# A change to a kernel

A Trainium2 kernel in raw Bass. Each change is traced through the code before it is run; then its result is given, and at the end why.

## The inputs

From the reference program:

~~~python
kernel_name = 'mk_macaron_d2_jaxref_r8_d0eea1'
~~~

The reference program's inputs, by name, type and shape:

~~~text
L0_attn_hidden_states: float32 [16, 512, 128]
L0_attn_Wq: float32 [128, 128]
L0_attn_bq: float32 [128]
L0_attn_Wk: float32 [128, 128]
L0_attn_bk: float32 [128]
L0_attn_Wv: float32 [128, 128]
L0_attn_bv: float32 [128]
L0_attn_Wo: float32 [128, 128]
L0_attn_bo: float32 [128]
L0_attn_ln_w: float32 [128]
L0_attn_ln_b: float32 [128]
L0_ffn_W: float32 [128, 128]
L0_ffn_b: float32 [128]
L0_ffn_V_r: float32 [128, 32]
L0_ffn_C: float32 [128, 32]
L1_attn_Wq: float32 [128, 128]
L1_attn_bq: float32 [128]
L1_attn_Wk: float32 [128, 128]
L1_attn_bk: float32 [128]
L1_attn_Wv: float32 [128, 128]
L1_attn_bv: float32 [128]
L1_attn_Wo: float32 [128, 128]
L1_attn_bo: float32 [128]
L1_attn_src_blocks: int32 [3]
L1_attn_tgt_blocks: int32 [3]
L1_ffn_gate_w: float32 [8, 128]
L1_ffn_w1: float32 [8, 128, 128]
L1_ffn_w2: float32 [8, 128, 128]
L1_ffn_w3: float32 [8, 128, 128]
L1_ffn_w1s: float32 [1, 128, 128]
L1_ffn_w2s: float32 [1, 128, 128]
L1_ffn_w3s: float32 [1, 128, 128]
~~~

## The kernel

This version passes the check below. Parts that the changes do not touch are left out, as marked.

~~~python
from contextlib import ExitStack
import numpy as np
import concourse.bass as bass
from concourse import mybir
F32 = mybir.dt.float32
F32R = mybir.dt.float32r
I32 = mybir.dt.int32
U32 = mybir.dt.uint32
ALU = mybir.AluOpType
ACT = mybir.ActivationFunctionType
AX_X = mybir.AxisListType.X
P = 128
NB = 16
S = 512
TC = S // P
NH = 16
HD = P // NH
NG = 4
ROWS = 32
NE = 8
PAIRS = 5
MASK_BLOCK = 64
NJ = S // MASK_BLOCK
TOKENS_OF_BLOCK = MASK_BLOCK // NH
EPS = 1e-5
RSQRT_GUESS = float(0x5F3759DF)
B_RING = 0
RING = 3
B_THIRD = 3
B_UT = 4
B_TP = 5
B_SIDE = 6
ADD0 = 3 * HD
def signals(nc, ctx, prefix, names):
    return {n: ctx.enter_context(nc.semaphore(f"{prefix}_{n}")) for n in names.split()}
W_FIRST = 2 * NG
WINDOWS = 3 * NG
MAX_AT = {2: (0, 0), 3: (0, 1), 4: (0, 2), 5: (0, 3),
          6: (1, 0), 7: (1, 1), 8: (1, 2), 9: (1, 3)}
SLOTS = 16
QUADS = 3
AT_PV, AT_SUMS, AT_TURN, AT_DIVIDE, AT_STATE, AT_QUERY = 1, 2, 4, 5, 7, 8
AT_ROWS_IN, AT_ROWS, AT_ROWS_OUT = 0, 11, 12
SPLIT = 6
LN_STEPS = 4
INV_STEPS = 6
GATE_STEPS = 4
STACK_STEPS = 2
class Side:
    def __init__(self, steps):
        self.steps, self.reached = steps, set()
    def step(self):
        mark = next(self.steps, DONE)
        if mark:
            self.reached.add(mark)
    def slot(self, held):
        if not (held and HOLD in self.reached):
            self.step()
    def run_to(self, mark):
        while not {mark, DONE} & self.reached:
            self.step()
SECOND_MADE, HOLD, DONE = "second made", "hold", "done"
def idle(n):
    for _ in range(n):
        yield
FFN_SIGNALS = "ln_ready xt_psum xt_ready y_ready xb_ready y_added"
MOE_SIGNALS = ("ln_ready xt_psum xt_ready xt_hi_ready xt_split logits_ready shifted exped gates_ready gu_ready tanh_ready "
               "h_ready ht_ready ht_copied down_ready added")
PRE_SIGNALS = ("x1_ready ln_ready xt_psum xt_ready qkv_psum v_ready hi_ready extra_ready dup_ready lo_ready "
               "op_psum op_act op_dve res_ready")
OUT_SIGNALS = "ot_psum ot_ready y_ready"
WIN_SIGNALS = ("st_ready exp_done pv_done ut_copied sm_ready sm_read tp_full tp_read state_ready qt_ready "
               "mx_ready qm_ready o0_ready")
class Plan:
    def __init__(self, parts):
        self.active = [w for w in range(WINDOWS) if ("first" if w < W_FIRST else "second") in parts]
        self.maxes = [w for w in MAX_AT if ("first", "second")[MAX_AT[w][0]] in parts]
        self.ring = []
        for w in range(WINDOWS):
            for u in range(SLOTS):
                if w in self.active:
                    self.ring.append(("st", w, u))
                if w in self.maxes:
                    self.ring.append(("sm", w, u))
        self.place = {unit: i for i, unit in enumerate(self.ring)}
    def rank(self, w):
        return sum(v < w for v in self.active)
    def max_rank(self, w):
        return sum(v < w for v in self.maxes)
    def number(self, unit):
        kind, w, i = unit
        return SLOTS * (self.rank(w) if kind == "st" else self.max_rank(w)) + i
    def bank(self, unit):
        return B_RING + self.place[unit] % RING
    def last_in_bank(self, unit):
        i = self.place[unit]
        return self.ring[i - RING] if i >= RING else None
def build(nc, x, ffn_wT, ffn_vT, ffn_cT, ffn_b, wqkv0, bqkv0, wo0, bo0, lnw, lnb,
          wqkv1, bqkv1, wo1, bo1, src, tgt, gateT, w13, w2, ident, consts, out):
    with ExitStack() as ctx:
        def sb(name, shape, dt=F32):
            return ctx.enter_context(nc.sbuf_tensor(name, shape, dt))
        ps = ctx.enter_context(nc.psum_tensor("ps", [P, 8, 512], F32))
# ... lines 104 to 124 left out
        maskb = sb("maskb", [P, NJ])
        x_next = sb("x_next", [P, TC, P])
        x_a = sb("x_a", [P, TC, P])
        x_b = sb("x_b", [P, TC, P])
        x_c = sb("x_c", [P, TC, P])
        R = sb("R", [P, TC, P])
        xn = sb("xn", [P, TC, P])
        xT = sb("xT", [P, S])
        O = [sb(f"O{i}", [P, TC, P]) for i in range(2)]
        stats = sb("stats", [P, TC, 6])
        mv = sb("mv", [P, TC, 2])
        rs_v = sb("rs_v", [P, P])
        rs_y = sb("rs_y", [P, P])
        rs_t = sb("rs_t", [P, P])
        stack = sb("stack", [P, TC * NH, ROWS])
        qstack = sb("qstack", [P, TC * NG, ROWS])
        extra = sb("extra", [P, 4, NJ])
        kpad = [sb(f"kpad{i}", [P, NH, S], F32R) for i in range(2)]
        qT = [sb(f"qT{i}", [P, NG * S], F32R) for i in range(2)]
        v_sb = [sb(f"v_sb{i}", [P, TC, NH, ROWS]) for i in range(2)]
        vT_all = sb("vT_all", [P, NG * S])
# ... lines 146 to 162 left out
        first = sb("first", [P, TC, NE])
# ... lines 164 to 167 left out
        loaded = ctx.enter_context(nc.semaphore("loaded"))
        zeroed = ctx.enter_context(nc.semaphore("zeroed"))
        prep = ctx.enter_context(nc.semaphore("prep"))
        weff_psum = ctx.enter_context(nc.semaphore("weff_psum"))
# ... lines 172 to 181 left out
        with nc.Block() as setup:
            @setup.sync
            def _(sp):
                for dst, source in loads:
                    sp.dma_start(dst, source).then_inc(loaded, 16)
                sp.wait_ge(loaded, 16 * len(loads))
            @setup.gpsimd
            def _(pool):
                zero = [extra[:], kpad[0][:].bitcast(F32), kpad[1][:].bitcast(F32), v_sb[0][:], qstack[:], mx[:],
                        gate[:], x_next[:], x_a[:], x_b[:], O[0][:], O[1][:]]
                for t in zero:
                    nc.gpsimd.memset(t, 0.0).then_inc(zeroed, 1)
                pool.wait_ge(zeroed, len(zero))
                nc.gpsimd.memset(extra[:, 0, 0:1], 1.0).then_inc(zeroed, 1)
                nc.gpsimd.memset(v_sb[0][:, :, :, HD:HD + 1], 1.0).then_inc(zeroed, 1)
                nc.gpsimd.memset(gate[:, :, NE:NE + 1], 1.0).then_inc(zeroed, 1)
            @setup.tensor
            def _(pe):
                pe.wait_ge(loaded, 16 * len(loads))
                nc.tensor.matmul(ps[:, B_SIDE, 0:P], vT[:], cT[:], start=True, stop=True).then_inc(weff_psum, 1)
            @setup.vector
            def _(dve):
                n = [0]
                def link(ins):
                    n[0] += 1
                    ins.then_inc(prep, 1)
                    dve.wait_ge(prep, n[0])
                dve.wait_ge(loaded, 16 * len(loads))
                dve.wait_ge(weff_psum, 1)
                link(nc.vector.tensor_tensor(weff[:], ps[:, B_SIDE, 0:P], weff[:], ALU.add))
                link(nc.vector.tensor_copy(w13_hi[:], w13_sb))
                link(nc.vector.tensor_tensor(w13_lo[:], w13_sb, w13_hi[:].bitcast(F32), ALU.subtract))
                link(nc.vector.tensor_scalar(weff[:], weff[:], 0.5, None, ALU.mult))
                link(nc.vector.tensor_scalar(bffn[:], bffn[:], 0.5, None, ALU.mult))
                scale = float(HD) ** -0.5
                link(nc.vector.tensor_scalar(wqkv[1][:, 0:P], wqkv[1][:, 0:P], scale, None, ALU.mult))
                link(nc.vector.tensor_scalar(bqkv[1][:, 0:P], bqkv[1][:, 0:P], scale, None, ALU.mult))
                link(nc.vector.tensor_copy(pairs_f[:], pairs_i[:]))
                own = con[:, 3 * NJ:3 * NJ + 1]
                for r in range(3):
                    link(nc.vector.tensor_scalar(hit[:, r, :], con[:, 2 * NJ:3 * NJ], pairs_f[:, 1, r:r + 1], None,
                                                 ALU.is_equal))
                    link(nc.vector.tensor_scalar(pairs_f[:, 0, r:r + 1], pairs_f[:, 0, r:r + 1], own, None,
                                                 ALU.is_equal))
                    link(nc.vector.tensor_scalar(hit[:, r, :], hit[:, r, :], pairs_f[:, 0, r:r + 1], None, ALU.mult))
                    link(nc.vector.tensor_tensor(maskb[:], con[:, 0:NJ] if r == 0 else maskb[:], hit[:, r, :],
                                                 ALU.max))
                link(nc.vector.tensor_scalar(maskb[:], maskb[:], -1.0, 1e9, ALU.add, ALU.mult))
                dve.wait_ge(zeroed, 1)
                link(nc.vector.tensor_copy(extra[:, 2, :], con[:, NJ:2 * NJ]))
                link(nc.vector.tensor_copy(extra[:, 3, :], maskb[:]))
        moved = ctx.enter_context(nc.semaphore("moved"))
        x_loaded = ctx.enter_context(nc.semaphore("x_loaded"))
        stored = ctx.enter_context(nc.semaphore("stored"))
        dve_step = ctx.enter_context(nc.semaphore("dve_step"))
        pool_step = ctx.enter_context(nc.semaphore("pool_step"))
        ffn = [signals(nc, ctx, f"ffn{k}", FFN_SIGNALS) for k in range(2)]
        moe = [signals(nc, ctx, f"moe{k}", MOE_SIGNALS) for k in range(2)]
        pre = [signals(nc, ctx, f"pre{k}", PRE_SIGNALS) for k in range(2)]
        res = [signals(nc, ctx, f"out{k}", OUT_SIGNALS) for k in range(2)]
        win = signals(nc, ctx, "win", WIN_SIGNALS)
        turn_seen = ctx.enter_context(nc.semaphore("turn_seen"))
        turn_begun = ctx.enter_context(nc.semaphore("turn_begun"))
        turn_end = ctx.enter_context(nc.semaphore("turn_end"))
        turn_go = ctx.enter_context(nc.semaphore("turn_go"))
# ... lines 247 to 250 left out
        KINDS = ("kq", "kqv")
        UNITS = [(tc, ep) for tc in range(TC) for ep in range(PAIRS)]
        def experts_of(ep):
            return 2 if ep < PAIRS - 1 else 1
        def unit_bank(n):
            return ps[:, (B_SIDE, B_SIDE + 1, B_THIRD)[n % 3], :]
        def bank_blocks(a, n):
            if a == 0:
                return [stack[:, tc * NH + NG * n:tc * NH + NG * n + NG, :] for tc in range(TC)]
            return [stack[:, NG * c:NG * c + NG, :] for c in range(4 * n, 4 * n + 4)]
        def token_view(a):
            if a == 0:
                return stack[:].rearrange("p (c h) e -> p c h e", c=TC)
            return stack[:].rearrange("p (h c) e -> p c h e", c=TC)
        def all_kinds(a):
            return "".join(NG * k for k in KINDS[a] + "w" * a)
        def copies(a, n, part):
            return all_kinds(a)[n] == "k" or n % 2 == part
        def copied(a, n, part):
            return sum(copies(a, i, part) for i in range(n))
        def operand_copies(a, n, part):
# ... lines 272 to 274 left out
            if kind == "k":
                pairs = []
                for j in range(2 * part, 2 * part + 2):
                    rows = slice(ROWS * j, ROWS * (j + 1))
                    if a == 0:
                        pairs.append((kpad[0][rows, NG * j + g, :], bank[rows, :]))
                    else:
                        dst = kpad[1][rows, NG * j:NG * j + NG, :].rearrange("r h (t c) -> r c (h t)", c=NH)
                        pairs.append((dst[:, 4 * g:4 * g + 4, :], by_four[rows, :, :]))
# ... lines 284 to 286 left out
            if a == 0:
                return [(qT[0][:, g * S:(g + 1) * S], bank)]
            dst = (qT[1] if kind == "q" else vT_all)[:].rearrange("p (x c) -> p c x", c=NH)
            return [(dst[:, 4 * g:4 * g + 4, :], by_four)]
        FULL = frozenset(("next", "first", "second", "last"))
        def turns(eng, turn):
            turn(-1, frozenset(("next",)))
            turn(0, frozenset(("next", "first")))
            turn(1, FULL - {"last"})
            with eng.Fori(2, NB) as b:
                turn(b, FULL)
            turn(NB, frozenset(("second", "last")))
            turn(NB + 1, frozenset(("last",)))
        def run_turn(parts, slot_work, start_second, dense, experts, prelude, output):
            def steps():
                if "second" in parts:
                    yield from experts(0)
                    yield from prelude(1)
                    yield SECOND_MADE
                if "last" in parts:
                    yield from output(1)
                    yield from experts(1)
                if "next" in parts:
                    yield from dense(0)
                if "first" in parts:
                    yield HOLD
                    yield from output(0)
                    yield from dense(1)
                if "next" in parts:
                    yield from prelude(0)
            plan = Plan(parts)
            side = Side(steps())
            for w in range(WINDOWS + 1):
                if w == SPLIT and "second" in parts:
                    side.run_to(SECOND_MADE)
                    start_second()
                for u in range(SLOTS if w < WINDOWS else AT_DIVIDE + 1):
                    slot_work(plan, w, u)
                    if plan.active:
                        side.slot((w, u) <= (W_FIRST, AT_DIVIDE))
            side.run_to(DONE)
        block = ctx.enter_context(nc.Block())
        @block.sync
        def _(sp):
            def turn(b, parts):
                if "next" in parts:
                    sp.dma_start(x_next[:], x_dram[(b + 1) % NB]).then_inc(x_loaded, 16)
                if "last" in parts:
                    sp.wait_ge(moe[1]["added"], len(UNITS))
                    sp.dma_start(out_dram[b - 2], x_c[:]).then_inc(stored, 16)
                    sp.wait_ge(stored, 16)
                sp.wait_ge(turn_end, (b + 2) * 4)
                sp.sem_inc(turn_seen, 1)
                for s in cleared:
                    sp.sem_clear(s)
                sp.sem_inc(turn_go, 1)
            turns(sp, turn)
        @block.tensor
        def _(pe):
            def turn_chunks(source, bank):
                for tc in range(TC):
                    ins = nc.tensor.transpose(ps[:, bank, tc * P:(tc + 1) * P], source[:, tc, :], id_sb[:])
                return ins
            def project(weight, width, bank):
                for tc in range(TC):
                    ins = nc.tensor.matmul(ps[:, bank, tc * width:(tc + 1) * width], xT[:, tc * P:(tc + 1) * P],
                                           weight, start=True, stop=True)
                return ins
            def dense(k):
                s = ffn[k]
                yield from idle(LN_STEPS)
                pe.wait_ge(s["ln_ready"], TC)
                turn_chunks(xn, B_SIDE).then_inc(s["xt_psum"], 1)
                yield
                pe.wait_ge(s["xt_ready"], 1)
                project(weff[:], P, B_SIDE + 1).then_inc(s["y_ready"], 1)
                yield
                yield
            def output(a):
                s = res[a]
                if a == 0:
                    pe.wait_ge(win["o0_ready"], 1)
                    pe.wait_ge(ffn[0]["y_added"], 1)
                turn_chunks(O[a], B_SIDE).then_inc(s["ot_psum"], 1)
                yield
                pe.wait_ge(s["ot_ready"], 1)
                project(wo[a][:], P, B_SIDE + 1).then_inc(s["y_ready"], 1)
                yield
                yield
            def prelude(a):
                s = pre[a]
                yield from idle((1 if a else 2) * LN_STEPS)
                pe.wait_ge(s["ln_ready"], TC)
                turn_chunks(xn, B_SIDE).then_inc(s["xt_psum"], 1)
                yield
                pe.wait_ge(s["xt_ready"], 1)
                for tc in range(TC):
                    if tc >= 2:
                        pe.wait_ge(s["v_ready"], tc - 1)
                    nc.tensor.matmul(ps[:, B_SIDE + tc % 2, 0:3 * P], xT[:, tc * P:(tc + 1) * P], wqkv[a][:],
                                     start=True, stop=True).then_inc(s["qkv_psum"], 1)
                    yield
                yield
                if a == 0:
                    yield from idle(INV_STEPS)
                def fill(n, blocks):
                    if n >= 2:
                        pe.wait_ge(s["op_act"], copied(a, n - 1, 0))
                        pe.wait_ge(s["op_dve"], copied(a, n - 1, 1))
                    for i, t in enumerate(blocks):
                        ins = nc.tensor.transpose(ps[:, B_SIDE + n % 2, i * P:(i + 1) * P], t, id_sb[:])
                    ins.then_inc(s["op_psum"], 1)
                for i, kind in enumerate(KINDS[a]):
                    yield from idle(STACK_STEPS)
                    if kind == "v":
                        pe.wait_ge(s["extra_ready"], i + 1)
                        pe.wait_ge(s["lo_ready"], i + 1)
                    else:
                        pe.wait_ge(s["v_ready"], TC)
                        pe.wait_ge(s["lo_ready"], i + 1)
                        pe.wait_ge(s["dup_ready"], i + 1)
                        pe.wait_ge(s["extra_ready"], i + 1)
                    for n in range(NG):
                        fill(NG * i + n, bank_blocks(a, n))
                        yield
                    yield
                if a == 1:
                    pe.wait_ge(s["op_act"], copied(a, 3 * NG, 0))
                    pe.wait_ge(s["op_dve"], copied(a, 3 * NG, 1))
                    for g in range(NG):
                        fill(3 * NG + g, [vT_all[:, g * S + kc * P:g * S + (kc + 1) * P] for kc in range(TC)])
                        yield
                    yield
                    pe.wait_ge(s["op_act"], copied(1, 4 * NG, 0))
                    pe.wait_ge(s["op_dve"], copied(1, 4 * NG, 1))
            def experts(k):
                s = moe[k]
                yield from idle(LN_STEPS)
                pe.wait_ge(s["ln_ready"], TC)
                turn_chunks(xn, B_SIDE).then_inc(s["xt_psum"], 1)
                yield
                pe.wait_ge(s["xt_ready"], 1)
                project(gate_sb[:], NE, B_SIDE + 1).then_inc(s["logits_ready"], 1)
                yield from idle(2 + GATE_STEPS)
                pe.wait_ge(s["gates_ready"], 1)
                pe.wait_ge(s["xt_split"], 1)
                yield
                for n in range(len(UNITS) + 2):
                    if n >= 2:
                        m = n - 2
                        pe.wait_ge(s["ht_copied"], m + 1)
                        ep = UNITS[m][1]
                        for i in range(experts_of(ep)):
                            ins = nc.tensor.matmul(unit_bank(m)[:, 2 * P:3 * P], hT[m % 2][:, i * P:(i + 1) * P],
                                                   w2_sb[:, 2 * ep + i, :], start=(i == 0),
                                                   stop=(i == experts_of(ep) - 1))
                        ins.then_inc(s["down_ready"], 1)
                    if n < len(UNITS):
                        tc, ep = UNITS[n]
                        cols = 2 * P * experts_of(ep)
                        if n >= 3:
                            pe.wait_ge(s["added"], n - 2)
                        hi, lo = (t[:, tc * P:(tc + 1) * P] for t in (xT_hi, xT_lo))
                        w_hi, w_lo = (t[:, 4 * P * ep:4 * P * ep + cols] for t in (w13_hi, w13_lo))
                        nc.tensor.matmul(unit_bank(n)[:, 0:cols], hi, w_hi, start=True, stop=False)
                        nc.tensor.matmul(unit_bank(n)[:, 0:cols], hi, w_lo, start=False, stop=False)
                        nc.tensor.matmul(unit_bank(n)[:, 0:cols], lo, w_hi,
                                         start=False, stop=True).then_inc(s["gu_ready"], 1)
                    yield
                    if 1 <= n <= len(UNITS):
                        m = n - 1
                        pe.wait_ge(s["h_ready"], m + 1)
                        for i in range(experts_of(UNITS[m][1])):
                            ins = nc.tensor.transpose(unit_bank(m)[:, i * P:(i + 1) * P],
                                                      hb[m % 2][:, i * P:(i + 1) * P], id_sb[:])
                        ins.then_inc(s["ht_ready"], 1)
                    yield
            def tp_fill(plan, blocks):
                if tp_n[0]:
                    pe.wait_ge(win["tp_read"], tp_n[0])
                for i, t in enumerate(blocks):
                    ins = nc.tensor.transpose(ps[:, B_TP, i * P:(i + 1) * P], t, id_sb[:])
                tp_n[0] += 1
                ins.then_inc(win["tp_full"], 1)
            def ring_wait(plan, unit):
                last = plan.last_in_bank(unit)
                if last:
                    pe.wait_ge(win["exp_done" if last[0] == "st" else "sm_read"], plan.number(last) + 1)
            def values(plan, w, kc):
                a, n = int(w >= W_FIRST), TC * plan.rank(w) + kc
                pe.wait_ge(win["exp_done"], NG * (n + 1))
                if kc == 0 and plan.rank(w):
                    pe.wait_ge(win["ut_copied"], plan.rank(w))
                for j in range(NG):
                    ins = nc.tensor.matmul(ps[ROWS * j:ROWS * (j + 1), B_UT, :],
                                           v_sb[a][:, kc, NG * (w % NG) + j, :], probs[:, n % QUADS, j, :],
                                           start=(kc == 0), stop=(kc == TC - 1))
                ins.then_inc(win["pv_done"], 1)
# ... lines 485 to 517 left out
            tp_n = [0]
            def turn(b, parts):
                tp_n[0] = 0
                run_turn(parts, slot_work, lambda: None, dense, experts, prelude, output)
                pe.drain().then_inc(turn_end, 1)
                pe.wait_ge(turn_go, b + 2)
                pe.sem_inc(turn_begun, 1)
            turns(pe, turn)
        @block.scalar
        def _(act):
            def copy_T(s, psum="xt_psum", ready="xt_ready"):
                act.wait_ge(s[psum], 1)
                nc.scalar.activation(xT[:], ps[:, B_SIDE, :], ACT.Copy).then_inc(s[ready], 1)
            def move(dst, source):
                moves[0] += 1
                nc.scalar.activation(dst[:], source[:], ACT.Copy).then_inc(moved, 1)
                act.wait_ge(moved, moves[0])
            def move_to_last():
                if "last" in now[0]:
                    act.wait_ge(stored, 16)
                act.wait_ge(pre[1]["res_ready"], 1)
                move(x_c, x_b)
            def dense(k):
                yield from idle(LN_STEPS)
                copy_T(ffn[k])
                yield
                yield
                yield
            def output(a):
                if a == 0 and "second" in now[0]:
                    move_to_last()
                copy_T(res[a], "ot_psum", "ot_ready")
                yield
                yield
                yield
            def prelude(a):
                s = pre[a]
                yield from idle(LN_STEPS)
                if a == 0 and "first" in now[0]:
                    act.wait_ge(ffn[1]["y_added"], 1)
                    move(x_b, x_a)
                yield from idle(0 if a else LN_STEPS)
                if a == 0:
                    act.wait_ge(s["xt_psum"], 1)
                    nc.scalar.activation(xT[:], ps[:, B_SIDE, :], ACT.Identity, bias=lnb_sb[:],
                                         scale=lnw_sb[:]).then_inc(s["xt_ready"], 1)
                else:
                    copy_T(s)
                yield
                yield from idle(5 if a else 5 + INV_STEPS)
                if a == 0:
                    act.wait_ge(s["res_ready"], 1)
                    move(x_a, x_next)
                for n, kind in enumerate(all_kinds(a)):
                    if n % NG == 0 and kind != "w":
                        yield from idle(STACK_STEPS)
                    if n % NG == 0:
                        yield
                    if copies(a, n, 0):
                        act.wait_ge(s["op_psum"], n + 1)
                        for dst, source in operand_copies(a, n, 0):
                            ins = nc.scalar.activation(dst, source, ACT.Copy)
                        ins.then_inc(s["op_act"], 1)
                    yield
            def experts(k):
                s = moe[k]
                yield from idle(LN_STEPS)
                copy_T(s)
                yield from idle(3)
                act.wait_ge(s["shifted"], 1)
                nc.scalar.activation(el[:], el[:], ACT.Exp).then_inc(s["exped"], 1)
                yield from idle(GATE_STEPS)
                act.wait_ge(s["gates_ready"], 1)
                yield
                for n in range(len(UNITS) + 2):
                    if n < len(UNITS):
                        tc, ep = UNITS[n]
                        act.wait_ge(s["gu_ready"], n + 1)
                        for i in range(experts_of(ep)):
                            e = 2 * ep + i
                            ins = nc.scalar.activation(th[n % 2][:, i * P:(i + 1) * P],
                                                       unit_bank(n)[:, 2 * P * i:2 * P * i + P],
                                                       ACT.Tanh, scale=gate_half[:, tc, e:e + 1])
                        ins.then_inc(s["tanh_ready"], 1)
                    yield
                    if 1 <= n <= len(UNITS):
                        m = n - 1
                        cols = P * experts_of(UNITS[m][1])
                        act.wait_ge(s["ht_ready"], m + 1)
                        nc.scalar.activation(hT[m % 2][:, 0:cols], unit_bank(m)[:, 0:cols],
                                             ACT.Copy).then_inc(s["ht_copied"], 1)
                    yield
            def slot_work(plan, w, u):
                if w in plan.active:
                    n = SLOTS * plan.rank(w) + u
                    quad = n // NG
                    if u % NG == 0 and quad >= QUADS:
                        act.wait_ge(win["pv_done"], quad - QUADS + 1)
                    act.wait_ge(win["st_ready"], n + 1)
                    nc.scalar.activation(probs[:, quad % QUADS, u % NG, :], ps[:, plan.bank(("st", w, u)), :],
                                         ACT.Exp).then_inc(win["exp_done"], 1)
            moves, now = [0], [None]
            def turn(b, parts):
                moves[0], now[0] = 0, parts
                run_turn(parts, slot_work, lambda: None, dense, experts, prelude, output)
                if "second" in parts and "first" not in parts:
                    move_to_last()
                act.drain().then_inc(turn_end, 1)
                act.wait_ge(turn_go, b + 2)
                act.sem_inc(turn_begun, 1)
            turns(act, turn)
        @block.vector
        def _(dve):
            steps = [0]
            def link(ins):
                steps[0] += 1
                ins.then_inc(dve_step, 1)
                dve.wait_ge(dve_step, steps[0])
            def rsqrt(v, y, t):
                link(nc.vector.tensor_scalar(y.bitcast(I32), v.bitcast(I32), -0.5, RSQRT_GUESS, ALU.mult, ALU.add))
                for i in range(3):
                    if i:
                        yield
                    link(nc.vector.scalar_tensor_tensor(out=t, in0=y, scalar=-0.5, in1=y, op0=ALU.mult,
                                                        op1=ALU.mult))
                    link(nc.vector.tensor_tensor(t, t, v, ALU.mult))
                    link(nc.vector.scalar_tensor_tensor(out=y, in0=t, scalar=1.5, in1=y, op0=ALU.add, op1=ALU.mult))
            def layernorm(src_tile, dst_tile, ready, v, y, t):
                for tc in range(TC):
                    ins = nc.vector.bn_stats(stats[:, tc, :], src_tile[:, tc, :])
                link(ins)
                for tc in range(TC):
                    ins = nc.vector.bn_aggr(mv[:, tc, :], stats[:, tc, :])
                link(ins)
                link(nc.vector.tensor_scalar(v, mv[:, :, 1], EPS, None, ALU.add))
                yield
                yield from rsqrt(v, y, t)
                for tc in range(TC):
                    nc.vector.tensor_scalar(dst_tile[:, tc, :], src_tile[:, tc, :], mv[:, tc, 0:1], y[:, tc:tc + 1],
                                            ALU.subtract, ALU.mult).then_inc(ready, 1)
                yield
            rs = (rs_v[:, 0:TC], rs_y[:, 0:TC], rs_t[:, 0:TC])
            def add_output(s, X):
                dve.wait_ge(s["y_ready"], 1)
                link(nc.vector.tensor_tensor(X[:].rearrange("p c d -> p (c d)"), ps[:, B_SIDE + 1, :],
                                             X[:].rearrange("p c d -> p (c d)"), ALU.add))
            def dense(k):
                X = (x_next, x_a)[k]
                if k == 0:
                    dve.wait_ge(x_loaded, 16)
                yield from layernorm(X, xn, ffn[k]["ln_ready"], *rs)
                yield
                yield
                dve.wait_ge(ffn[k]["xb_ready"], 1)
                add_output(ffn[k], X)
                dve.sem_inc(ffn[k]["y_added"], 1)
                yield
            def output(a):
                yield
                yield
                add_output(res[a], (x_a, x_c)[a])
                yield
            def prelude(a):
                s = pre[a]
                X = (x_next, x_b)[a]
                if a == 0:
                    yield from layernorm(X, R, s["x1_ready"], *rs)
                    dve.wait_ge(s["x1_ready"], TC)
                    yield from layernorm(R, xn, s["ln_ready"], *rs)
                else:
                    yield from layernorm(X, xn, s["ln_ready"], *rs)
                yield
                yield
                for tc in range(TC):
                    bank = ps[:, B_SIDE + tc % 2, :]
                    dve.wait_ge(s["qkv_psum"], tc + 1)
                    nc.vector.tensor_tensor(qkv[:, tc, :], bank[:, 0:2 * P], bqkv[a][:, 0:2 * P], ALU.add)
                    dst = v_sb[0][:, tc, :, 0:HD] if a == 0 else \
                        squares[:, tc, 0:P].rearrange("p (h d) -> p h d", d=HD)
                    nc.vector.tensor_tensor(dst, bank[:, 2 * P:3 * P].rearrange("p (h d) -> p h d", d=HD),
# ... lines 698 to 701 left out
                if a == 0:
                    link(nc.vector.tensor_tensor(squares, qkv, qkv, ALU.mult))
                    link(nc.vector.tensor_reduce(rs_v[:].rearrange("p (c h) -> p c h", c=TC),
                                                 squares.rearrange("p c (h d) -> p c h d", d=HD), AX_X, ALU.add))
                    yield
# ... lines 707 to 715 left out
                for n, kind in enumerate(all_kinds(a)):
                    i = n // NG
                    if n % NG == 0 and kind != "w":
                        if i:
                            dve.wait_ge(s["op_psum"], NG * i)
                        if kind == "v":
                            nc.vector.tensor_copy(view[:, :, :, 0:HD], squares[:, :, 0:P].rearrange(
                                "p c (h d) -> p c h d", d=HD)).then_inc(s["lo_ready"], 1)
                        else:
                            off = P if kind == "k" else 0
                            source = qkv[:, :, off:off + P].rearrange("p c (h d) -> p c h d", d=HD)
                            lo = HD if kind == "k" else 2 * HD
                            nc.vector.tensor_copy(view[:, :, :, 0:HD].bitcast(F32R), source).then_inc(s["hi_ready"], 1)
                            dve.wait_ge(s["hi_ready"], i + 1)
                            nc.vector.tensor_tensor(view[:, :, :, lo:lo + HD].bitcast(F32R), source,
                                                    view[:, :, :, 0:HD], ALU.subtract).then_inc(s["lo_ready"], 1)
                        yield from idle(STACK_STEPS)
                    if n % NG == 0:
                        yield
                    if copies(a, n, 1):
                        dve.wait_ge(s["op_psum"], n + 1)
                        for dst, source in operand_copies(a, n, 1):
                            ins = nc.vector.tensor_copy(dst, source)
                        ins.then_inc(s["op_dve"], 1)
                    yield
            def experts(k):
                s = moe[k]
                X = (x_b, x_c)[k]
                yield from layernorm(X, xn, s["ln_ready"], *rs)
                yield
                dve.wait_ge(s["xt_ready"], 1)
                nc.vector.tensor_copy(xT_hi[:], xT[:]).then_inc(s["xt_hi_ready"], 1)
                yield
                dve.wait_ge(s["logits_ready"], 1)
                logits = ps[:, B_SIDE + 1, 0:TC * NE].rearrange("p (c e) -> p c e", e=NE)
                link(nc.vector.tensor_reduce(lmax[:], logits, AX_X, ALU.max))
                nc.vector.tensor_tensor(el[:], logits, lmax[:].unsqueeze(2).to_broadcast([P, TC, NE]),
                                        ALU.subtract).then_inc(s["shifted"], 1)
                yield
                dve.wait_ge(s["xt_hi_ready"], 1)
                nc.vector.tensor_tensor(xT_lo[:], xT[:], xT_hi[:].bitcast(F32), ALU.subtract).then_inc(s["xt_split"], 1)
                yield
                dve.wait_ge(s["exped"], 1)
                link(nc.vector.tensor_reduce(lmax[:], el[:], AX_X, ALU.add))
                link(nc.vector.reciprocal(lmax[:], lmax[:]))
# ... lines 761 to 771 left out
                for tc in range(TC):
                    for i, dst in enumerate((first, second)):
                        ins = nc.vector.tensor_scalar(dst[:, tc, :], numbers, idxf[:, tc, i:i + 1], top[:, tc, i:i + 1],
                                                      ALU.is_equal, ALU.mult)
                link(ins)
                yield
                link(nc.vector.tensor_tensor(gate[:, :, 0:NE], first[:], second[:], ALU.add))
                link(nc.vector.tensor_scalar(gate_half[:], gate[:], 0.5, None, ALU.mult))
                nc.vector.tensor_tensor(gate_sq[:], gate_half[:], gate[:], ALU.mult).then_inc(s["gates_ready"], 1)
                dve.wait_ge(s["gates_ready"], 1)
                yield
                for n in range(len(UNITS) + 2):
                    yield
                    if n >= 2:
                        m = n - 2
                        tc = UNITS[m][0]
                        dve.wait_ge(s["down_ready"], m + 1)
                        if m:
                            dve.wait_ge(s["added"], m)
                        nc.vector.scalar_tensor_tensor(out=X[:, tc, :], in0=unit_bank(m)[:, 2 * P:3 * P], scalar=0.5,
                                                       in1=X[:, tc, :], op0=ALU.mult,
                                                       op1=ALU.add).then_inc(s["added"], 1)
                    if n < len(UNITS):
                        tc, ep = UNITS[n]
                        count = experts_of(ep)
                        gu = unit_bank(n)[:, 0:2 * P * count].rearrange("p (e x) -> p e x", e=count)
                        dve.wait_ge(s["tanh_ready"], n + 1)
                        link(nc.vector.scalar_tensor_tensor(
                            out=th[n % 2][:, 0:P * count].rearrange("p (e x) -> p e x", e=count),
                            in0=th[n % 2][:, 0:P * count].rearrange("p (e x) -> p e x", e=count),
                            scalar=1.0, in1=gu[:, :, 0:P], op0=ALU.add, op1=ALU.mult))
                        for i in range(count):
                            e = 2 * ep + i
                            ins = nc.vector.scalar_tensor_tensor(out=hb[n % 2][:, i * P:(i + 1) * P],
                                                                 in0=th[n % 2][:, i * P:(i + 1) * P],
                                                                 scalar=gate_sq[:, tc, e:e + 1], in1=gu[:, i, P:2 * P],
                                                                 op0=ALU.mult, op1=ALU.mult)
                        ins.then_inc(s["h_ready"], 1)
                    if n == len(UNITS) + 1:
                        dve.wait_ge(s["added"], len(UNITS))
                    yield
            bank_tp = ps[:, B_TP, :].rearrange("p (x e) -> p x e", e=ROWS)
            tp_n = [0]
            def tp_wait():
                tp_n[0] += 1
                dve.wait_ge(win["tp_full"], tp_n[0])
# ... lines 818 to 869 left out
            def start_second():
                dve.wait_ge(pre[1]["op_act"], copied(1, len(all_kinds(1)), 0))
            def turn(b, parts):
                steps[0] = tp_n[0] = 0
                run_turn(parts, slot_work, start_second, dense, experts, prelude, output)
                dve.drain().then_inc(turn_end, 1)
                dve.wait_ge(turn_go, b + 2)
                dve.sem_inc(turn_begun, 1)
            turns(dve, turn)
        @block.gpsimd
        def _(pool):
            def wide(tile):
                return tile[:].unsqueeze(1).to_broadcast([P, TC, P])
            def dense(k):
                yield from idle(LN_STEPS)
                X = (x_next, x_a)[k]
                pool.wait_ge(ffn[k]["ln_ready"], TC)
                nc.gpsimd.tensor_tensor(X[:], X[:], wide(bffn), ALU.add).then_inc(ffn[k]["xb_ready"], 1)
                yield
                yield
                yield
            def output(a):
                yield
                yield
                yield
            def experts(k):
                yield from idle(LN_STEPS + 5 + GATE_STEPS + 2 * (len(UNITS) + 2) - 1)
            def prelude(a):
                s = pre[a]
                X = (x_next, x_b)[a]
                yield from idle((1 if a else 2) * LN_STEPS)
                if a == 0:
                    pool.wait_ge(s["x1_ready"], TC)
                    nc.gpsimd.tensor_tensor(X[:], X[:], R[:], ALU.add).then_inc(pool_step, 1)
                    pool.wait_ge(pool_step, 1)
                else:
                    pool.wait_ge(s["ln_ready"], TC)
                nc.gpsimd.tensor_tensor(X[:], X[:], wide(bo[a]), ALU.add).then_inc(s["res_ready"], 1)
                yield
                yield from idle(5 if a else 5 + INV_STEPS)
                for i, kind in enumerate(KINDS[a]):
                    if i:
                        pool.wait_ge(s["op_psum"], NG * i)
                    if kind == "v":
                        nc.gpsimd.memset(stack[:, :, HD:HD + 1], 1.0).then_inc(s["extra_ready"], 1)
                    else:
                        columns = extra[:, 2 * a + i, :].unsqueeze(1).to_broadcast([P, TC * NH, NJ])
                        nc.gpsimd.tensor_copy(stack[:, :, ADD0:ROWS], columns).then_inc(s["extra_ready"], 1)
                        off = 2 * HD if kind == "k" else HD
                        pool.wait_ge(s["hi_ready"], i + 1)
                        nc.gpsimd.tensor_copy(stack[:, :, off:off + HD], stack[:, :, 0:HD]).then_inc(s["dup_ready"], 1)
                    yield from idle(STACK_STEPS + NG + 1)
                if a == 1:
                    yield from idle(NG + 1)
            def turn(b, parts):
                run_turn(parts, lambda plan, w, u: None, lambda: None, dense, experts, prelude, output)
                pool.drain().then_inc(turn_end, 1)
                pool.wait_ge(turn_go, b + 2)
                pool.sem_inc(turn_begun, 1)
            turns(pool, turn)
def kernel(**inputs):
# ... lines 931 to 933 left out
    def cat(*ws):
        return np.ascontiguousarray(np.concatenate(ws, axis=-1))
# ... lines 936 to 942 left out
    consts = np.concatenate([static, own[:, None] == blocks, np.tile(blocks, (P, 1)), own[:, None]], 1)
# ... lines 944 to 959 left out
    args = {k: nc.dram_tensor(f"in_{k}", v.shape, mybir.dt.from_np(v.dtype), kind="ExternalInput").ap()
            for k, v in arrays.items()}
    shape = arrays["x"].shape
    args["out"] = nc.dram_tensor("out_0", shape, F32, kind="ExternalOutput").ap()
# ... lines 964 to 967 left out
~~~

## The check

Each version is built for the chip and then run in the instruction-level simulator with its race detector on. The run must end, and the outputs must be finite and agree with the reference within bounds. A version can fail by a data race, a semaphore race, a deadlock, NaN or inf, wrong values, a read of memory that it has not written, or a refusal by the build. The simulator fills memory that was never written with NaN and refuses most reads of bytes that still belong to an earlier tile.

## Change 1, to the kernel above

~~~diff
--- before.py
+++ after.py
@@ -64,8 +64,8 @@
     for _ in range(n):
         yield
 FFN_SIGNALS = "ln_ready xt_psum xt_ready y_ready xb_ready y_added"
-MOE_SIGNALS = ("ln_ready xt_psum xt_ready xt_hi_ready xt_split logits_ready shifted exped gates_ready gu_ready tanh_ready "
-               "h_ready ht_ready ht_copied down_ready added")
+MOE_SIGNALS = ("ln_ready xt_psum xt_ready xt_hi_ready xt_split logits_ready shifted exped gates_ready gu_ready "
+               "tanh_ready h_ready ht_ready ht_copied down_ready added")
 PRE_SIGNALS = ("x1_ready ln_ready xt_psum xt_ready qkv_psum v_ready hi_ready extra_ready dup_ready lo_ready "
                "op_psum op_act op_dve res_ready")
 OUT_SIGNALS = "ot_psum ot_ready y_ready"
@@ -133,6 +133,9 @@
         O = [sb(f"O{i}", [P, TC, P]) for i in range(2)]
         stats = sb("stats", [P, TC, 6])
         mv = sb("mv", [P, TC, 2])
+        early_stats = sb("early_stats", [P, TC, 6])
+        early_mv = sb("early_mv", [P, TC, 2])
+        early_rs = sb("early_rs", [P, 3, TC])
         rs_v = sb("rs_v", [P, P])
         rs_y = sb("rs_y", [P, P])
         rs_t = sb("rs_t", [P, P])
@@ -300,20 +303,20 @@
         def run_turn(parts, slot_work, start_second, dense, experts, prelude, output):
             def steps():
                 if "second" in parts:
-                    yield from experts(0)
-                    yield from prelude(1)
+                    yield from experts(0, False)
+                    yield from prelude(1, False)
                     yield SECOND_MADE
                 if "last" in parts:
-                    yield from output(1)
-                    yield from experts(1)
+                    yield from output(1, False)
+                    yield from experts(1, "next" in parts)
                 if "next" in parts:
-                    yield from dense(0)
+                    yield from dense(0, "last" in parts)
                 if "first" in parts:
                     yield HOLD
-                    yield from output(0)
-                    yield from dense(1)
+                    yield from output(0, "next" in parts)
+                    yield from dense(1, False)
                 if "next" in parts:
-                    yield from prelude(0)
+                    yield from prelude(0, "first" in parts)
             plan = Plan(parts)
             side = Side(steps())
             for w in range(WINDOWS + 1):
@@ -352,17 +355,17 @@
                     ins = nc.tensor.matmul(ps[:, bank, tc * width:(tc + 1) * width], xT[:, tc * P:(tc + 1) * P],
                                            weight, start=True, stop=True)
                 return ins
-            def dense(k):
+            def dense(k, early):
                 s = ffn[k]
-                yield from idle(LN_STEPS)
+                yield from idle(0 if early else LN_STEPS)
                 pe.wait_ge(s["ln_ready"], TC)
-                turn_chunks(xn, B_SIDE).then_inc(s["xt_psum"], 1)
+                turn_chunks(R if k == 0 else xn, B_SIDE).then_inc(s["xt_psum"], 1)
                 yield
                 pe.wait_ge(s["xt_ready"], 1)
                 project(weff[:], P, B_SIDE + 1).then_inc(s["y_ready"], 1)
                 yield
                 yield
-            def output(a):
+            def output(a, early):
                 s = res[a]
                 if a == 0:
                     pe.wait_ge(win["o0_ready"], 1)
@@ -373,9 +376,9 @@
                 project(wo[a][:], P, B_SIDE + 1).then_inc(s["y_ready"], 1)
                 yield
                 yield
-            def prelude(a):
+            def prelude(a, early):
                 s = pre[a]
-                yield from idle((1 if a else 2) * LN_STEPS)
+                yield from idle((1 if a or early else 2) * LN_STEPS)
                 pe.wait_ge(s["ln_ready"], TC)
                 turn_chunks(xn, B_SIDE).then_inc(s["xt_psum"], 1)
                 yield
@@ -419,7 +422,7 @@
                     yield
                     pe.wait_ge(s["op_act"], copied(1, 4 * NG, 0))
                     pe.wait_ge(s["op_dve"], copied(1, 4 * NG, 1))
-            def experts(k):
+            def experts(k, early):
                 s = moe[k]
                 yield from idle(LN_STEPS)
                 pe.wait_ge(s["ln_ready"], TC)
@@ -537,26 +540,26 @@
                     act.wait_ge(stored, 16)
                 act.wait_ge(pre[1]["res_ready"], 1)
                 move(x_c, x_b)
-            def dense(k):
-                yield from idle(LN_STEPS)
+            def dense(k, early):
+                yield from idle(0 if early else LN_STEPS)
                 copy_T(ffn[k])
                 yield
                 yield
                 yield
-            def output(a):
+            def output(a, early):
                 if a == 0 and "second" in now[0]:
                     move_to_last()
                 copy_T(res[a], "ot_psum", "ot_ready")
                 yield
                 yield
                 yield
-            def prelude(a):
+            def prelude(a, early):
                 s = pre[a]
-                yield from idle(LN_STEPS)
+                yield from idle((1 if a or early else 2) * LN_STEPS - 1)
                 if a == 0 and "first" in now[0]:
                     act.wait_ge(ffn[1]["y_added"], 1)
                     move(x_b, x_a)
-                yield from idle(0 if a else LN_STEPS)
+                yield
                 if a == 0:
                     act.wait_ge(s["xt_psum"], 1)
                     nc.scalar.activation(xT[:], ps[:, B_SIDE, :], ACT.Identity, bias=lnb_sb[:],
@@ -579,7 +582,7 @@
                             ins = nc.scalar.activation(dst, source, ACT.Copy)
                         ins.then_inc(s["op_act"], 1)
                     yield
-            def experts(k):
+            def experts(k, early):
                 s = moe[k]
                 yield from idle(LN_STEPS)
                 copy_T(s)
@@ -642,7 +645,7 @@
                                                         op1=ALU.mult))
                     link(nc.vector.tensor_tensor(t, t, v, ALU.mult))
                     link(nc.vector.scalar_tensor_tensor(out=y, in0=t, scalar=1.5, in1=y, op0=ALU.add, op1=ALU.mult))
-            def layernorm(src_tile, dst_tile, ready, v, y, t):
+            def layernorm(src_tile, dst_tile, ready, stats, mv, v, y, t):
                 for tc in range(TC):
                     ins = nc.vector.bn_stats(stats[:, tc, :], src_tile[:, tc, :])
                 link(ins)
@@ -656,32 +659,47 @@
                     nc.vector.tensor_scalar(dst_tile[:, tc, :], src_tile[:, tc, :], mv[:, tc, 0:1], y[:, tc:tc + 1],
                                             ALU.subtract, ALU.mult).then_inc(ready, 1)
                 yield
-            rs = (rs_v[:, 0:TC], rs_y[:, 0:TC], rs_t[:, 0:TC])
+            rs = (stats, mv, rs_v[:, 0:TC], rs_y[:, 0:TC], rs_t[:, 0:TC])
+            rs_early = (early_stats, early_mv, early_rs[:, 0, :], early_rs[:, 1, :], early_rs[:, 2, :])
+            along = [iter(())]
+            def norm_next():
+                dve.wait_ge(x_loaded, 16)
+                yield from layernorm(x_next, R, ffn[0]["ln_ready"], *rs_early)
             def add_output(s, X):
                 dve.wait_ge(s["y_ready"], 1)
                 link(nc.vector.tensor_tensor(X[:].rearrange("p c d -> p (c d)"), ps[:, B_SIDE + 1, :],
                                              X[:].rearrange("p c d -> p (c d)"), ALU.add))
-            def dense(k):
+            def dense(k, early):
                 X = (x_next, x_a)[k]
-                if k == 0:
-                    dve.wait_ge(x_loaded, 16)
-                yield from layernorm(X, xn, ffn[k]["ln_ready"], *rs)
+                if k == 1:
+                    yield from layernorm(X, xn, ffn[1]["ln_ready"], *rs)
+                    next(along[0], None)
+                elif not early:
+                    yield from norm_next()
                 yield
                 yield
                 dve.wait_ge(ffn[k]["xb_ready"], 1)
                 add_output(ffn[k], X)
                 dve.sem_inc(ffn[k]["y_added"], 1)
                 yield
-            def output(a):
-                yield
+            def output(a, early):
+                if early:
+                    along[0] = layernorm(x_next, R, pre[0]["x1_ready"], *rs_early)
+                    next(along[0])
+                yield
+                if early:
+                    next(along[0])
                 yield
                 add_output(res[a], (x_a, x_c)[a])
-                yield
-            def prelude(a):
+                if early:
+                    next(along[0])
+                yield
+            def prelude(a, early):
                 s = pre[a]
                 X = (x_next, x_b)[a]
                 if a == 0:
-                    yield from layernorm(X, R, s["x1_ready"], *rs)
+                    if not early:
+                        yield from layernorm(X, R, s["x1_ready"], *rs)
                     dve.wait_ge(s["x1_ready"], TC)
                     yield from layernorm(R, xn, s["ln_ready"], *rs)
                 else:
@@ -738,7 +756,7 @@
                             ins = nc.vector.tensor_copy(dst, source)
                         ins.then_inc(s["op_dve"], 1)
                     yield
-            def experts(k):
+            def experts(k, early):
                 s = moe[k]
                 X = (x_b, x_c)[k]
                 yield from layernorm(X, xn, s["ln_ready"], *rs)
@@ -780,7 +798,10 @@
                 nc.vector.tensor_tensor(gate_sq[:], gate_half[:], gate[:], ALU.mult).then_inc(s["gates_ready"], 1)
                 dve.wait_ge(s["gates_ready"], 1)
                 yield
+                along[0] = norm_next() if early else iter(())
                 for n in range(len(UNITS) + 2):
+                    if n < LN_STEPS:
+                        next(along[0], None)
                     yield
                     if n >= 2:
                         m = n - 2
@@ -880,24 +901,24 @@
         def _(pool):
             def wide(tile):
                 return tile[:].unsqueeze(1).to_broadcast([P, TC, P])
-            def dense(k):
-                yield from idle(LN_STEPS)
+            def dense(k, early):
+                yield from idle(0 if early else LN_STEPS)
                 X = (x_next, x_a)[k]
                 pool.wait_ge(ffn[k]["ln_ready"], TC)
                 nc.gpsimd.tensor_tensor(X[:], X[:], wide(bffn), ALU.add).then_inc(ffn[k]["xb_ready"], 1)
                 yield
                 yield
                 yield
-            def output(a):
-                yield
-                yield
-                yield
-            def experts(k):
+            def output(a, early):
+                yield
+                yield
+                yield
+            def experts(k, early):
                 yield from idle(LN_STEPS + 5 + GATE_STEPS + 2 * (len(UNITS) + 2) - 1)
-            def prelude(a):
+            def prelude(a, early):
                 s = pre[a]
                 X = (x_next, x_b)[a]
-                yield from idle((1 if a else 2) * LN_STEPS)
+                yield from idle((1 if a or early else 2) * LN_STEPS)
                 if a == 0:
                     pool.wait_ge(s["x1_ready"], TC)
                     nc.gpsimd.tensor_tensor(X[:], X[:], R[:], ALU.add).then_inc(pool_step, 1)
~~~

### Trace

1. The diff, hunk by hunk.
- MOE_SIGNALS: the string is re-split, with the same names.
- New SBUF: early_stats (96 B), early_mv (32 B) and early_rs (48 B) per partition.
- run_turn: an `early` flag for each stage. experts(1) is early with "next", dense(0) with "last", output(0) with "next", prelude(0) with "first".
- PE: dense(0) idles 0 steps when early and transposes R instead of xn. The prelude idle is shortened.
- ACT: the idles of dense and prelude change.
- DVE: layernorm takes stats and mv. norm_next writes R and increments ffn0 ln_ready. It is driven inside experts(1), trips 0..3. The x1 layernorm is driven inside output(0) and dense(1).
- Pool: idles only.

2. String and space. MOE_SIGNALS keeps all 16 names, and the literal join keeps the blank before "tanh_ready". Growth is 176 B per partition.

3. Generator lengths. layernorm yields once after v, twice in rsqrt and once after the normalise: 4. norm_next is therefore finished by four `next` calls at n = 0..3, and the fourth issues the four ln_ready increments. For x1, output(0) makes three calls, and `next(along[0], None)` in dense(1) makes the fourth, which issues x1_ready. prelude(0) then waits for `x1_ready` >= 4. No call is missing. In turns 0 and 1 "last" is absent, so dense(0) runs norm_next itself.

4. Step counts. Early dense is 3 yields on PE, ACT, DVE and Pool. ACT prelude(1): idle(3) plus a yield = 4. Early prelude(0) is the same 4; the non-early one is 7 + 1 = 8. The DVE count matches, since the x1 layernorm is skipped when early. The engines stay aligned.

5. Operands. early_rs[:, 0, :] is [128, 4] F32, like rs_v[:, 0:TC]; the bitcast to I32 keeps 4-byte elements. bn_stats writes early_stats before bn_aggr reads it, with `link` between. Written before read: closed.

6. Is R overwritten while PE transposes it? The x1 normalise comes after DVE dense(0), whose add_output waits `y_ready`. PE issues that project after `xt_ready`, which follows `xt_psum` on the last transpose. Closed. In turn -1 the same chain protects R.

7. x_next. The load is covered by `dve.wait_ge(x_loaded, 16)` in norm_next. Pool adds bffn after ln_ready >= 4, so the normalise reads are complete. The x1 statistics follow the linked add_output. Pool adds R after x1_ready >= 4. ACT moves x_next after res_ready. Closed.

8. early_mv and early_rs reuse. Rewriting them in output(0) follows DVE's wait on xb_ready, which Pool increments only after ln_ready >= 4. All four readers are done.

9. Which waits did the old ln_ready carry? Before the change DVE ran dense(0)'s layernorm after the last trip of experts(1), hence after `dve.wait_ge(s["added"], len(UNITS))`. PE's `pe.wait_ge(s["ln_ready"], TC)` in dense(0) therefore also meant that DVE had read every expert bank. Now ln_ready reaches 4 at trip n = 3. Does another wait replace it?

10. Banks at the end of experts(1), with unit_bank(n) = (6, 7, 3)[n % 3]: unit 17 in bank 3, unit 18 in bank 6, unit 19 in bank 7. DVE reads columns 256..383 of bank 6 for unit 18 at n = 20 (added becomes 19), and those of bank 7 for unit 19 at n = 21 (added becomes 20). PE's own waits on added are `n - 2` for n <= 19, so at most 17. The other late waits are h_ready >= 20 and ht_copied >= 20. h_ready 20 is issued by DVE at n = 19, before both reads. ht_copied comes from ACT, which depends on PE's ht_ready. Neither orders added 19 or 20.

11. Next on PE: `turn_chunks(R, B_SIDE)` fills bank 6, columns 0..511. After xt_ready, `project(weff[:], P, B_SIDE + 1)` fills bank 7, columns 0..511, overwriting unit 19's down result at 256..383. xt_ready comes from ACT's copy_T, which waits only for xt_psum. DVE's y_ready wait holds DVE, not PE.

12. Can the interleaved slots order these? In a FULL turn experts(0) is 56 steps, prelude(1) 36 and the mark 1, then output(1) 3. experts(1) begins at step 96 and its loop at 108. PE's down for unit 19 is step 150, the R transpose step 152 (window 9, slot 8), the project step 153 (slot 9). DVE's add for unit 18 is step 149 (slot 5), and for unit 19 step 151, after slot 7's work.

13. Window 9 also carries "sm" units. In the ring st(9,9) sits three places behind sm(9,7), so `ring_wait` there asks for sm_read of sm(9,7), and st(9,8) asks for sm(9,6). If DVE reads each unit in its own slot, sm_read of slot 6 comes after the unit-18 add in DVE's order, which may cover bank 6. sm_read of slot 7 is issued before the unit-19 add, so bank 7 stays uncovered. slot_work of PE and DVE is partly left out, so a lag or a lookahead there could add an order; no printed line does.

14. Earlier hand-overs for comparison. output(0) has an explicit `pe.wait_ge(ffn[0]["y_added"], 1)`. dense(1) waits for an ln_ready issued after add_output. prelude(0) waits for one issued after dense(1)'s add. Only the experts(1) to dense(0) hand-over lost its order.

15. Consequence. The Trainium skill's page on PSUM states that TensorE writing and VectorE reading one bank and quadrant at once is a collision, and that guarding goes by bank. The engines are independent and ordered only by semaphores. The unit-19 accumulate into x_c may meet the project's write in bank 7, and bank 6 depends on hidden slot waits.

16. Deadlock check: norm_next adds only the x_loaded wait, and that DMA is issued at the turn's start with no wait ahead of it. None found.

17. Weighing: buffers, counts and reuse of R close. The open fault is the missing order between DVE's last expert reads and PE's early writes to banks 7 and perhaps 6, from turn 2 on. The forecast is a data race in PSUM, with a remaining chance that left-out slot waits close it.

Verdict before the run: it fails with a data race (chance of passing: 35 in 100).

### Result

The version failed with a data race.

~~~text
PsumBankConflict: PSUM bank conflict (core 0): PE WRITE(ps) and the earlier DVE READ(ps) both use PSUM bank 7, partitions 0-31, and nothing orders them: the earlier instruction is DVE instruction #1377 and engine PE is only synchronized with DVE instructions through #1376.
Prior Instruction I-10611 : DVE TensorScalarPtr wait:S[moe1_added]>=19 out=[dt.float32@x_c_set+384:[[512, 128], [1, 128]]] in=[dt.float32@ps_set+3840:[[4096, 128], [1, 128]], 0.5, dt.float32@x_c_set+384:[[512, 128], [1, 128]]] op0=AluOpType.mult reverse0=False op1=AluOpType.add reverse1=False apply_transpose=False is_tensor_scalar_addr=False is_scalar_tensor_tensor=True is_tensor_tensor_scan=False negate_second_output=False  update:S[moe1_added]++1
Current Instruction I-4496 :  PE Matmult wait:S[ffn0_xt_ready]>=1 out=[dt.float32@ps_set+3584:[[4096, 128], [1, 128]]] in=[dt.float32@weff_set:[[128, 128], [1, 128]], dt.float32@xT_set:[[512, 128], [1, 128]]] start_tensor_calc=True stop_tensor_calc=True tile_size=(128, 128) tile_position=(0, 0) 
~~~

## Trying a fix

Steps 9 to 11 found this: PE's ffn0 project into bank 7 meets DVE #1377, unit 19's read, because ln_ready no longer follows the last added. A repair must order both; PE's early dense, before its first write, covers banks 6 and 7 alike.

~~~diff
--- before.py
+++ after.py
@@ -360,4 +360,6 @@
                 yield from idle(0 if early else LN_STEPS)
                 pe.wait_ge(s["ln_ready"], TC)
+                if early:
+                    pe.wait_ge(moe[1]["added"], len(UNITS))
                 turn_chunks(R if k == 0 else xn, B_SIDE).then_inc(s["xt_psum"], 1)
                 yield
~~~

The count of 20 is reached only after DVE has read units 18 and 19, so the transposes into bank 6 and the project into bank 7 both follow. DVE's last add is step 151 and needs PE only up to its last down, step 150; PE waits at step 152, so no cycle shows. A left-out slot wait that looks ahead, or a fault hidden behind this one, is the small remaining risk. Chance of passing: 90 in 100.

The patched version passed the check.

The pass confirms that the wait removes the conflict and brings no deadlock in this build; the patched version was not run on a chip. It cures the fault. Bank 6 alone needs only 19 adds, so the transposes wait for one add more than they need; a wait for 20 before the project would serve bank 7. The forecast's "needs PE only up to its last down" is too narrow: DVE's work for slot 7 comes first, and its lines are partly left out.

## Why change 1 failed

Before the change, DVE's `dve.wait_ge(s["added"], len(UNITS))` came ahead of the `dense(0)` layernorm, so PE's wait for `ln_ready` also proved that the expert banks had been read.

The deciding rule is in the message and on the Trainium skill's PSUM page: a TensorE write and a VectorE read of one bank and quadrant collide even at disjoint columns. On a chip, an overlap would raise `PSUM_COLLISION` and could corrupt the value read.

The trace in hindsight. The forecast was right. Steps 9 to 11 decided it.

Step 13 rested on left-out `slot_work` lines and said so. The result settles its doubt for bank 7: no slot wait orders the project behind the unit-19 add. The unit-18 add of bank 6 comes earlier in DVE's order, and the message reports nothing against the transposes, which PE issues before the project. Bank 6 was thus probably covered in this build, although the order stated at the project does not by itself prove the order at the earlier transposes. By step 13's ring, the wait ahead of the transposes is for `sm_read` of sm(9,6), and the wait ahead of the project is for that of sm(9,7). That these waits give the order is likely, not shown, since `slot_work` is partly left out. The patched version does not depend on it, since its wait precedes the transposes.

To carry over. When a producer's step is hoisted earlier to overlap other work, list what else its semaphore proved to each waiter, here that DVE had finished with PSUM banks 6 and 7. Check that another wait still covers the last reads before those banks are rewritten.
